# A change to a kernel

A Trainium2 kernel in raw Bass. Each change is traced through the code before it is run; then its result is given, and at the end why.

## The inputs

The reference program's inputs, by name, type and shape:

~~~text
L0_attn_hidden_states: float32 [8, 256, 256]
L0_attn_Wi: float32 [256, 256]
L0_attn_Wf: float32 [256, 256]
L0_attn_Wg: float32 [256, 256]
L0_attn_g_norm_weight: float32 [256]
L0_attn_Wo: float32 [256, 256]
L0_ffn_gate_w: float32 [8, 256]
L0_ffn_router_bias: float32 [8]
L0_ffn_W1: float32 [8, 256, 176]
L0_ffn_W3: float32 [8, 256, 176]
L0_ffn_W2: float32 [8, 176, 256]
L0_ffn_sw1: float32 [352, 256]
L0_ffn_sw3: float32 [352, 256]
L0_ffn_sw2: float32 [256, 352]
L1_attn_Wq: float32 [256, 256]
L1_attn_bq: float32 [256]
L1_attn_Wk: float32 [256, 256]
L1_attn_bk: float32 [256]
L1_attn_Wv: float32 [256, 256]
L1_attn_bv: float32 [256]
L1_attn_Wo: float32 [256, 256]
L1_attn_bo: float32 [256]
L1_ffn_gate_w: float32 [256, 16]
L1_ffn_expert_bias: float32 [16]
L1_ffn_shared_gate_w: float32 [256, 128]
L1_ffn_shared_up_w: float32 [256, 128]
L1_ffn_shared_down_w: float32 [128, 256]
L1_ffn_experts_gate_up: float32 [16, 256, 256]
L1_ffn_experts_down: float32 [16, 128, 256]
~~~

## The kernel

This version passes the check below. Parts that the changes do not touch are left out, as marked.

~~~python
import numpy as np
import concourse.bass as bass
from concourse import mybir
from contextlib import ExitStack
F32 = mybir.dt.float32
F16 = mybir.dt.float16
I32 = mybir.dt.int32
ALU = mybir.AluOpType
ACT = mybir.ActivationFunctionType
AX = mybir.AxisListType
P = 128
D = 256
KD = D // P
# ... lines 14 to 18 left out
NTT = T // P
GT = 4
NG = NTT // GT
GW = GT * P
EPS = 1e-5
HEADS = 4
HD = D // HEADS
# ... lines 26 to 29 left out
class Moe:
    def __init__(self, experts, hidden, shared):
# ... lines 32 to 36 left out
        self.KS = [min(P, shared - k) for k in range(0, shared, P)]
MOE0 = Moe(8, 176, 352)
MOE1 = Moe(16, 128, 128)
MAXE = 16
Q = 32
def macaron_kernel(nc, a, out):
    ctx = ExitStack()
    with ctx:
# ... lines 45 to 48 left out
        X = sb("X", [P, NTT, D])
        XT = sb("XT", [P, KD, T])
        XN = sb("XN", [P, NTT, D])
        Y2 = sb("Y2", [P, NTT, D])
# ... lines 53 to 59 left out
        spare = sb("spare", [P, MOE1.TILES])
        below = {n: sb(n + "_below", [P, m.E]) for n, m in (("f0", MOE0), ("f1", MOE1))}
        region = sb("region", [P, MAXE])
        zeros = sb("zeros", [P, D])
        epsc = sb("epsc", [P, 1])
        unused = sb("unused", [P, 1])
        w13_at = sb("w13", [P, KD * MOE1.E * 2 * MOE1.H])
        w2_at = sb("w2", [P, MOE1.E * D])
        LAYERS = {}
        for n, m in (("f0", MOE0), ("f1", MOE1)):
            w2 = w2_at[:, :].rearrange("p (k e d) -> p k e d", k=len(m.KH), e=m.E)
            LAYERS[n] = dict(
# ... lines 72 to 75 left out
                w2=[w2[0:kp, k] for k, kp in enumerate(m.KH)],
                s1=sb(n + "_s1", [P, KD, m.SH]),
                s3=sb(n + "_s3", [P, KD, m.SH]),
                s2=sb(n + "_s2", [P, len(m.KS), D]),
            )
        hw = {n: sb("h_" + n, [P, KD, D]) for n in ("wf", "wi", "wg", "wo")}
        hnorm = sb("h_norm", [P, KD])
        aw = {n: sb("a_" + n, [P, KD, D]) for n in ("wq", "wk", "wv", "wo")}
        abq = sb("a_bq", [P, KD])
        abk = sb("a_bk", [P, KD])
        abv = sb("a_bv", [P, D])
        abo = sb("a_bo", [P, D])
# ... lines 88 to 145 left out
        xs = [c(D) for _ in range(R)]
# ... lines 147 to 150 left out
        ys = [c(D) for _ in range(R)]
# ... lines 152 to 157 left out
        HTS = 9
        f_HT = c(HTS, GW)
# ... lines 160 to 182 left out
        vv = c(2, BT, D)
# ... lines 184 to 190 left out
        bank = [ctx.enter_context(nc.psum_tensor(f"bank{i}", [P, 512], F32)) for i in range(8)]
        x_rows = nc.dram_tensor("slot_rows", (MAXE * SPACE, D), F32, kind="Internal").ap()
        y_slots = nc.dram_tensor("result_slots", (MOE1.TILES * P, D), F32, kind="Internal").ap()
        y_rows = {n: nc.dram_tensor(n + "_result_rows", (2 * T + L["m"].TILES * P, D), F32, kind="Internal").ap()
                  for n, L in LAYERS.items()}
# ... lines 196 to 200 left out
        for n in ("f0", "h", "f1", "a"):
            if n in LAYERS:
                L = LAYERS[n]
                order.append((n + "_router", [(L["router"][:, :, 0:L["m"].E], a[n + "_router"]), (L["bias"], a[n + "_bias"])]))
                order.append((n + "_shared", [(L["s1"], a[n + "_s1"]), (L["s3"], a[n + "_s3"]), (L["s2"], a[n + "_s2"])]))
                k0 = 0
                w2 = []
                for k, kp in enumerate(L["m"].KH):
                    w2.append((L["w2"][k], a[n + "_w2"][k0:k0 + kp]))
                    k0 += kp
                order.append((n + "_experts", [(L["w13"], a[n + "_w13"])] + w2))
            elif n == "h":
# ... lines 213 to 242 left out
        BY_DVE = {"f0": 2, "f1": 0, "h": GT, "a": 0}
        def stage(number, kind, prev):
# ... lines 245 to 248 left out
            mixes = kind in LAYERS
# ... lines 250 to 252 left out
            if mixes:
                m = LAYERS[kind]["m"]
                nk, tiles = len(m.KS), m.TILES
                totals |= dict(combined1=NTT, slotted=NG, rows_out=16 * 2 * NTT, rl_psum=NG, rl_copied=NG, lg_psum=NG, scored=NG,
                               route=ROUTE_STEPS, both=NG, carried=NG, pos_psum=NG, listed=1, list_psum=1, experts=1, starts=1, closed=1,
                               up=NG * nk, silu=NG * nk, hid=NG * nk, down=NTT, shared_added=NTT)
                if prev is None:
# ... lines 260 to 265 left out
            elif kind == "h":
# ... lines 267 to 275 left out
            got |= {k: [count(f"{k}{q}", n) for q, n in enumerate(each)] for k, each in lists.items()}
            got |= dict(kind=kind, prev=prev, mixes=mixes, nd=nd, x_new=count(f"x_new{number % 2}", NTT))
            return got
        stages, prev = [], None
        kinds = ["f0", "h", "f0", "f1", "a", "f1"]
        for number, kind in enumerate(kinds):
            prev = stage(number, kind, prev)
            stages.append(prev)
        for s, follows in zip(stages, stages[1:] + [None]):
            s["next"] = follows
        EARLY = 2
        def early(s):
            return s["prev"] is not None and s["prev"]["kind"] == "a"
        def logits_bank(s, g):
            return bank[0 if early(s) and g < EARLY else 6]
        def scores_bank(s, g):
            return bank[0][:, P:] if early(s) and g < EARLY else bank[7][:, :]
        def ripe(b, c):
            h = 2 * b + c - 6
            return (h // 4, h % 4) if h >= 0 else (-1, 0)
        out_stored = sem("out_stored")
        def normalised(eng, s, g, t):
            nd = s["nd"]
            if t < nd:
                eng.wait_ge(*s["xn_dve"](nd * g + t + 1))
            else:
                eng.wait_ge(*s["xn_act"]((GT - nd) * g + t - nd + 1))
# ... lines 303 to 311 stand in the diff
        def after(j, n):
            return not known(j) or j >= n
        def rounds(eng, tiles, body, more=0, ahead=None):
            ahead = ahead or (lambda j, n: None)
            turned = (tiles - 2 * R) // R
            rest = 2 * R - 2 + turned * R
            ahead(0, 2 * R - 2)
            for j in range(2 * R - 2):
                body(j, j % R, j // R)
            with eng.Fori(1, turned + 1) as i:
                ahead(R * i + R - 2, R)
                for u in range(R - 2, 2 * R - 2):
                    body(R * i + u, u % R, i + u // R)
            ahead(rest, tiles - rest)
# ... lines 326 to 334 left out
        def _(sp):
# ... lines 336 to 342 left out
            sp.wait_ge(routers_set, len(LAYERS))
# ... lines 344 to 351 left out
            for n, s in enumerate(stages):
                if not s["mixes"]:
                    continue
                tiles = LAYERS[s["kind"]]["m"].TILES
                held = {}
                E = LAYERS[s["kind"]]["m"].E
                if s["prev"] is None:
# ... lines 359 to 364 left out
                def starts(j, n):
                    _, held["rows"] = nc.values_load_multi_w_load_instructions(
# ... lines 367 to 369 left out
                    held["first"] = j if known(j) else R - 2
                def load_rows(j, q, r):
                    row = held["rows"][j - held["first"] if known(j) else (q - held["first"]) % R]
                    if known(j) and j == 0:
                        if s["prev"] is None:
# ... lines 375 to 388 left out
                if s["prev"] is None:
                    for e in range(MAXE):
                        sp.dma_start(x_rows[e * SPACE:(e + 1) * SPACE, :].rearrange("(t p) d -> p t d", p=P),
                                     zeros[:, :].unsqueeze(1).broadcast_to((P, SPACE // P, D))).then_inc(regions_zero, 16)
                if s["kind"] == "f0" and stages[n + 1]["kind"] == "f1":
# ... lines 394 to 399 left out
            sp.wait_ge(out_stored, 16 * 2 * NG)
        @block.gpsimd
        def _(pool):
            for n in LAYERS:
                pool.memset(LAYERS[n]["router"][:, :, :], 0.0).then_inc(routers_set, 1)
            pool.memset(epsc[:, :], EPS).then_inc(eps_set, 1)
            pool.memset(zeros[:, :], 0.0).then_inc(zeros_set, 1)
            def scatter(dst, idx, src, done):
                pool.indirect_dma_start(out=dst, out_offset=bass.IndirectOffsetOnAxis(ap=idx, axis=0),
                                        in_=src, in_offset=None).then_inc(done.sem, 16)
            def in_turn(s, g, t):
                if early(s) and g == 0:
                    pool.wait_ge(*s["prev"]["s_psum"](12 + t))
                elif s["kind"] == "f0":
# ... lines 414 to 422 stand in the diff
                    elif g == 3:
                        pool.wait_ge(*s["up"](1))
            for n, s in enumerate(stages):
                if not s["mixes"]:
                    continue
                tiles = LAYERS[s["kind"]]["m"].TILES
                for g in range(NG):
                    pool.wait_ge(*s["slotted"](g + 1))
                    if n == 2 and g == 0:
                        pool.wait_ge(regions_zero, 16 * MAXE)
                    for i in range(GT * g, GT * (g + 1)):
                        in_turn(s, g, i - GT * g)
                        for k in range(2):
                            scatter(x_rows, slots[:, k, i:i + 1], XN[:, i, :], s["rows_out"])
# ... lines 437 to 441 left out
                if follows and follows["kind"] == "a":
                    pool.wait_ge(*follows["xn_act"](NTT))
                    for g in range(NG):
                        span = slice(GT * g, GT * (g + 1))
                        pool.tensor_tensor(X[:, span, :], X[:, span, :], abo[:, :].unsqueeze(1).broadcast_to((P, GT, D)),
                                           ALU.add).then_inc(follows["bo"].sem, 1)
        @block.scalar
        def _(act):
            act.wait_ge(eps_set, 1)
            act.activation(unused[:, :], epsc[:, :], ACT.Sqrt)
            def stdev(s, g):
                act.wait_ge(*s["aggr"](g + 1))
                act.activation(sd[:, bass.ds(g * GT, GT)], mv[:, bass.ds(g * GT, GT), 1], ACT.Sqrt,
                               bias=epsc[:, :]).then_inc(s["stdev"].sem, 1)
# ... lines 456 to 465 left out
            def copy_pairs(s, g, banks):
                copy_pair(s, g, 0, banks[0])
                copy_pair(s, g, 1, banks[1])
            def copy_xT(s, g, t, banks=2):
                act.wait_ge(*s["xT_psum"](GT * g + t + 1))
                act.activation(XT[:, :, bass.ds((GT * g + t) * P, P)],
                               bank[t % banks][:, 0:D].rearrange("p (k n) -> p k n", k=KD),
                               ACT.Copy).then_inc(s["xT"].sem, 1)
# ... lines 474 to 476 left out
            def score(s, g):
                E = LAYERS[s["kind"]]["m"].E
# ... lines 479 to 482 left out
            def mixture(s):
                L = LAYERS[s["kind"]]
                m = L["m"]
                nk = len(m.KS)
                def shared_silu(n):
                    kp = m.KS[n % nk]
                    act.wait_ge(*s["up"](n + 1))
                    if n >= 2:
                        act.wait_ge(*s["hid"](n - 1))
                    act.activation(f_sg[n % 2][0:kp, :], bank[2 + n % 2][0:kp, :], ACT.Silu).then_inc(s["silu"].sem, 1)
                if not early(s):
                    stdev(s, 0)
                    normalise(s, 0)
                for g in range(EARLY if early(s) else 0, NG):
                    if not (early(s) and g == EARLY):
                        copy_pairs(s, g, (0, 1))
                    if g and nk > 1:
                        shared_silu(2 * g - 2)
                        shared_silu(2 * g - 1)
                    logits(s, g)
                    if nk == 1 and not early(s):
                        score(s, g)
                    if g + 1 < NG:
                        stdev(s, g + 1)
                    if nk > 1 or early(s):
                        score(s, g)
# ... lines 509 to 515 stand in the diff
                    if after(j, 2):
                        act.wait_ge(*s["r_up"](j - 1))
                    act.activation(xsT[q % 2], bank[q % 2][:, 0:D].rearrange("p (k n) -> p k n", k=KD),
                                   ACT.Copy).then_inc(s["r_xT"].sem, 1)
                def silu(j, q, r):
                    act.wait_ge(*s["r_up"](j + 1))
                    if after(j, 2):
                        act.wait_ge(*s["r_hid"](j - 1))
                    act.activation(sg[q % 2][:, 0:m.H], bank[2 + q % 2][:, 0:m.H], ACT.Silu).then_inc(s["r_silu"].sem, 1)
                def y(j, q, r):
                    act.wait_ge(*s["r_down"](j + 1))
                    if after(j, R):
                        act.wait_ge(*s["y_out"][q](16 * r))
                    act.activation(ys[q], bank[6 + q % 2][:, 0:D], ACT.Copy).then_inc(s["r_y"].sem, 1)
                def step(j, q, r):
                    if not known(j) or j < m.TILES:
                        silu(j, q, r)
                    if not known(j) or j + 2 < m.TILES:
                        xT(j + 2, (q + 2) % R, None)
                    if after(j, 2):
                        y(j - 2, (q - 2) % R, r if q >= 2 else r - 1)
# ... lines 537 to 543 stand in the diff
                    for c in range(KD):
                        n = KD * g + c
                        f, i, gate = (bank[2 + (3 * n + k) % 4][:, :] for k in range(3))
                        act.wait_ge(*s["f_psum"](n + 1))
                        if g:
                            act.wait_ge(*s["scan"](n - KD + 1))
                        act.activation(g_keep[c], f, ACT.Sigmoid).then_inc(s["keep"].sem, 1)
                        act.activation(g_in[c], f, ACT.Sigmoid, scale=-1.0).then_inc(s["in_"].sem, 1)
                        act.wait_ge(*s["i_psum"](n + 1))
                        act.activation(g_si[c], i, ACT.Sigmoid).then_inc(s["si"].sem, 1)
                        if c and g + 1 < NG:
                            copy_xT(s, g + 1, 0, banks=1)
                            copy_xT(s, g + 1, 1, banks=1)
                        act.wait_ge(*s["g_psum"](n + 1))
                        if g >= 2:
                            act.wait_ge(*s["ms_psum"](g - 1))
                        act.activation(g_sq[:, g % 2, c, :], gate, ACT.Square).then_inc(s["sq"].sem, 1)
                        if g:
                            act.wait_ge(*s["t"](n - KD + 1))
                        act.activation(g_gw[c], gate, ACT.Copy, scale=hnorm[:, c:c + 1]).then_inc(s["gw"].sem, 1)
                    if g + 1 < NG:
                        copy_xT(s, g + 1, 2, banks=1)
                        copy_xT(s, g + 1, 3, banks=1)
                def mean_squares(half):
                    act.wait_ge(*s["ms_psum"](2 * half + 2))
                    act.activation(g_ms[:, 2 * GT * half:2 * GT * (half + 1)], bank[1][:, 2 * GT * half:2 * GT * (half + 1)],
                                   ACT.Sqrt, scale=1.0 / D, bias=epsc[:, :]).then_inc(s["ms"].sem, 1)
                def second(g):
                    for c in range(KD):
                        n = KD * g + c
                        act.wait_ge(*s["scan"](n + 1))
# ... lines 575 to 584 stand in the diff
                    if g + 2 < NG:
                        stdev(s, g + 2)
                    if g == 2:
                        mean_squares(0)
                    second(g)
                mean_squares(1)
            def attention(s):
                follows = s["next"]
                def queries(b, side):
                    act.wait_ge(*s["q_psum"](b + 1))
                    for c in range(KD):
                        act.activation(qT[:, side, c, :], bank[1][:, c * S:(c + 1) * S], ACT.Identity,
                                       bias=abq[:, c:c + 1]).then_inc(s["q"].sem, 1)
                def keys(b, side):
# ... lines 599 to 664 left out
            for s in stages:
                if s["mixes"]:
                    mixture(s)
                elif s["kind"] == "h":
# ... lines 669 to 672 left out
        def _(pe):
            loaded(pe, "const")
            def transpose_x(s, g, t, banks=2):
                i = GT * g + t
                normalised(pe, s, g, t)
                if i >= banks:
                    pe.wait_ge(*s["xT"](i - banks + 1))
                for k in range(KD):
                    last = pe.transpose(bank[t % banks][:, k * P:(k + 1) * P], XN[:, i, k * P:(k + 1) * P], ident[:, :])
                last.then_inc(s["xT_psum"].sem, 1)
# ... lines 683 to 689 left out
            def transpose_pairs(s, g, banks):
                for h in range(2):
                    if g:
                        pe.wait_ge(*s["xT"](2 * (g - 1) + h + 1))
                    transpose_pair(s, g, h, banks[h])
            def logits(s, g):
                L = LAYERS[s["kind"]]
                pe.wait_ge(*s["xT"](2 * (g + 1)))
                for k in range(KD):
                    for t in range(GT):
                        last = pe.matmul(logits_bank(s, g)[t * Q:(t + 1) * Q, 0:P], L["router"][:, k, :],
# ... lines 701 to 706 left out
            def logits_back(s, g):
                pe.wait_ge(*s["rl_copied"](g + 1))
                if early(s) and g == EARLY:
                    pe.wait_ge(*s["prev"]["x_new"](NTT))
                if g:
                    placed(s, g)
                pe.transpose(scores_bank(s, g)[:, 0:P], lgT, ident[:, :]).then_inc(s["lg_psum"].sem, 1)
            def positions(s, g):
                E = LAYERS[s["kind"]]["m"].E
                pe.wait_ge(*s["both"](g + 1))
                pos = scores_bank(s, g)[:, P:P + (GT + 1) * E]
                marks = f_m16[:, g, 0:(GT + 1) * E]
                pe.matmul(pos, before16[:, :], marks, start=True, stop=False, skip_group_check=True)
                for i in range(GT):
                    n = GT - i
                    last = pe.matmul(pos[:, (i + 1) * E:].rearrange("p (t e) -> p t e", e=E), ones16[:, :],
# ... lines 723 to 728 stand in the diff
                E, nk = m.E, len(m.KS)
                def shared_up(n):
                    g, c = n // nk, n % nk
                    kp = m.KS[c]
                    if n >= 2:
                        pe.wait_ge(*s["hid"](n - 1))
                    for w, b in ((L["s1"], 2), (L["s3"], 4)):
                        for k in range(KD):
# ... lines 737 to 755 stand in the diff
                    for k in range(2):
                        last = pe.transpose(bank[7][0:1, (2 + k) * P:(3 + k) * P], f_list[:, k:k + 1], ident[:, :])
                    last.then_inc(s["list_psum"].sem, 1)
                def slot_tokens():
                    pe.wait_ge(*s["marks"](2))
                    pe.wait_ge(*s["r_hT"](MAP_STEP - 2))
                    for k in range(2):
                        for i in range(NTT):
                            last = pe.matmul(map_bank[:, 2 * P + k * m.TILES:2 * P + (k + 1) * m.TILES], f_lo16[k][:, i, :],
                                             f_tok16[k][:, i, 0:m.TILES], start=(i == 0), stop=(i == NTT - 1))
                    last.then_inc(s["map_psum"].sem, 1)
                for g in range(EARLY if early(s) else 0, NG):
                    if not (early(s) and g == EARLY):
                        transpose_pairs(s, g, (0, 1))
                    if g and nk > 1:
                        shared_up(2 * g - 1)
                        positions(s, g - 1)
                    if g == 0:
                        loaded(pe, s["kind"] + "_router")
# ... lines 775 to 798 stand in the diff
                    shared_up(2)
                    shared_up(3)
                def xT(j, q, r):
                    pe.wait_ge(*s["row_in"][q](16 * (r + 1)))
                    if after(j, 2):
                        pe.wait_ge(*s["r_xT"](j - 1))
                    for k in range(KD):
                        last = pe.transpose(bank[q % 2][:, k * P:(k + 1) * P], xs[q][:, k * P:(k + 1) * P], ident[:, :])
                    last.then_inc(s["r_xT_psum"].sem, 1)
                chosen = {}
                def experts(j):
                    n = min(2 * R, m.TILES - j)
                    _, got = nc.values_load_multi_w_load_instructions(
                        f_eid[0:1, j:j + n], engines=(mybir.EngineType.PE,), min_val=0, max_val=E - 1,
# ... lines 813 to 815 left out
                def up(j, q, r):
# ... lines 817 to 820 left out
                    for k in range(KD):
                        last = pe.matmul(bank[2 + q % 2][:, 0:2 * m.H], xsT[q % 2][:, k, :],
                                         L["w13"][:, k, bass.ds(e, 1), :], start=(k == 0), stop=(k == KD - 1))
                    last.then_inc(s["r_up"].sem, 1)
                def hid(j, q, r):
# ... lines 826 to 830 left out
                    for k, kp in enumerate(m.KH):
                        last = pe.transpose(bank[4 + q % 2][0:kp, k * P:(k + 1) * P],
                                            hh[q % 2][:, k * kp:(k + 1) * kp], ident[:, :])
                    last.then_inc(s["r_hT_psum"].sem, 1)
                def down(j, q, r):
# ... lines 836 to 839 left out
                    for k, kp in enumerate(m.KH):
                        last = pe.matmul(bank[6 + q % 2][:, 0:D], hT[q % 2][0:kp, k, :],
                                         L["w2"][k][:, bass.ds(e, 1), :], start=(k == 0), stop=(k == len(m.KH) - 1))
                    last.then_inc(s["r_down"].sem, 1)
                def step(j):
# ... lines 845 to 847 left out
                    if j < m.TILES:
                        up(j, q, None)
                    if j % (2 * R) == 2 * R - 3 and j + 3 < m.TILES:
                        experts(j + 3)
                    if j + 2 < m.TILES:
                        xT(j + 2, (q + 2) % R, (j + 2) // R)
                    if 1 <= j <= m.TILES:
                        hid(j - 1, (q - 1) % R, None)
                    if j >= 2:
                        down(j - 2, (q - 2) % R, None)
                loaded(pe, s["kind"] + "_experts")
                pe.wait_ge(*s["experts"](1))
                experts(0)
                xT(0, 0, 0)
                xT(1, 1, 0)
# ... lines 863 to 877 stand in the diff
                        n = KD * g + c
                        for k, (w, psum) in enumerate((("wf", s["f_psum"]), ("wi", s["i_psum"]), ("wg", s["g_psum"]))):
                            m = 3 * n + k
                            if m >= 4:
                                pe.wait_ge(*(s["in_"], s["t1"], s["gw"])[(m - 4) % 3]((m - 4) // 3 + 1))
                            for kk in range(KD):
                                last = pe.matmul(bank[2 + m % 4][:, :], hw[w][:, kk, c * P:(c + 1) * P],
                                                 XT[:, kk, g * GW:(g + 1) * GW], start=(kk == 0), stop=(kk == KD - 1))
                            last.then_inc(psum.sem, 1)
                            if g + 1 < NG and c and k:
                                transpose_x(s, g + 1, 2 * k - 2, banks=1)
                                transpose_x(s, g + 1, 2 * k - 1, banks=1)
                        if c == 0 and g:
                            squares(g - 1)
# ... lines 892 to 900 left out
                def project_out(g):
                    pe.wait_ge(*s["t"](KD * (g + 1)))
                    for t in range(GT):
# ... lines 904 to 906 left out
                        for c in range(KD):
                            last = pe.matmul(bank[6 + t % 2][:, 0:D], g_t[:, g % 2, c, t * P:(t + 1) * P], hw["wo"][:, c, :],
# ... lines 909 to 911 left out
                pe.wait_ge(*s["prev"]["shared_added"](NTT))
# ... lines 913 to 919 left out
            def attention(s):
                follows = s["next"]
# ... lines 922 to 939 left out
                def values(b, side):
# ... lines 941 to 945 left out
                    for t in range(BT):
                        for k in range(KD):
                            last = pe.matmul(bank[7][:, t * D:(t + 1) * D], XT[:, k, (BT * b + t) * P:(BT * b + t + 1) * P],
                                             aw["wv"][:, k, :], start=(k == 0), stop=(k == KD - 1))
                    last.then_inc(s["v_psum"].sem, 1)
                def scores(b, c, side):
                    if c == 0:
                        pe.wait_ge(*s["k"](KD * (b + 1)))
                    if b == 0 and c == 0:
                        pe.wait_ge(*s["prev"]["shared_added"](NTT))
# ... lines 956 to 987 left out
                def project_out(b, side):
# ... lines 989 to 993 left out
                    for t in range(BT):
                        for c in range(KD):
                            last = pe.matmul(bank[7][:, t * D:(t + 1) * D], fT[:, side, c, t * P:(t + 1) * P],
# ... lines 997 to 1043 left out
            for s in stages:
                if s["mixes"]:
                    mixture(s)
                elif s["kind"] == "h":
# ... lines 1048 to 1051 left out
        def _(dve):
            def constants():
                loaded(dve, "const")
                for n in LAYERS:
                    below_region(n)
                dve.tensor_scalar(region[:, :], iota[:, 0:MAXE], float(SPACE), None, ALU.mult).then_inc(numbers_set, 1)
                dve.tensor_copy(tokens[:, :], tokens16[:, :]).then_inc(numbers_set, 1)
                dve.wait_ge(numbers_set, 2 + len(LAYERS))
            def below_region(n):
                E = LAYERS[n]["m"].E
                dve.tensor_scalar(below[n][:, :], iota[:, 0:E], float(E), None, ALU.subtract).then_inc(numbers_set, 1)
            def shared_add(s, g):
                for h in range(2):
                    dve.wait_ge(*s["down"](GT * g + 2 * (h + 1)))
                    for t in (2 * h, 2 * h + 1):
                        i = GT * g + t
                        dve.scalar_tensor_tensor(X[:, i, :], down_bank(s, g, h)[:, t % 2 * D:(t % 2 + 1) * D], 0.5, X[:, i, :],
# ... lines 1069 to 1076 stand in the diff
                    for i in (2 * u, 2 * u + 1):
                        dve.scalar_tensor_tensor(X[:, i, :], XN[:, i, :], wts[:, 0, i:i + 1], X[:, i, :],
                                                 ALU.mult, ALU.add).then_inc(s["combined1"].sem, 1)
                    for i in (2 * u, 2 * u + 1):
                        dve.wait_ge(*s["combined1"](i + 1))
                        dve.scalar_tensor_tensor(X[:, i, :], Y2[:, i, :], wts[:, 1, i:i + 1], X[:, i, :],
                                                 ALU.mult, ALU.add).then_inc(s["x_new"].sem, 1)
            def taken(s, g):
                if s["prev"] is None:
                    dve.wait_ge(x_in[g], 16)
                else:
                    if s["prev"]["mixes"]:
                        combine(s["prev"], g)
                    dve.wait_ge(*s["prev"]["x_new"](GT * (g + 1)))
            def statistics(s, first, end):
# ... lines 1092 to 1118 left out
            def routing(s):
                L = LAYERS[s["kind"]]
                m = L["m"]
                E, nk, NT = m.E, len(m.KS), m.TILES
# ... lines 1123 to 1138 left out
                def choose(g, first=True, second=True):
                    span = slice(GT * g, GT * (g + 1))
                    if first:
# ... lines 1142 to 1145 left out
                        chain(dve.tensor_tensor(sel, by_expert(f_score, g),
                                                L["bias"][:, :].unsqueeze(1).broadcast_to((P, GT, E)), ALU.add))
# ... lines 1148 to 1173 left out
                def tile_lists():
# ... lines 1175 to 1177 left out
                    if s["prev"] is None:
# ... lines 1179 to 1196 left out
                def weights():
# ... lines 1198 to 1202 left out
                    if s["kind"] == "f0":
# ... lines 1204 to 1256 left out
                def shared_hidden(first, end):
                    for n in range(first, end):
                        g, c = n // nk, n % nk
                        kp = m.KS[c]
                        dve.wait_ge(*s["silu"](n + 1))
                        if n >= HTS:
                            dve.wait_ge(*s["down"](GT * ((n - HTS) // nk + 1)))
                        dve.tensor_tensor(f_HT[0:kp, n % HTS, :], f_sg[n % 2][0:kp, :], bank[4 + n % 2][0:kp, :],
                                          ALU.mult).then_inc(s["hid"].sem, 1)
                return dict(steps=steps, choose=choose, place=place, tile_lists=tile_lists, copy_lists=copy_lists,
                            weights=weights, close_slots=close_slots, split_slots=split_slots, mark=mark,
                            copy_map=copy_map, rows=rows, shared_hidden=shared_hidden)
            ahead = {}
            def mixture(s):
                L = LAYERS[s["kind"]]
                m = L["m"]
                nk, NT = len(m.KS), m.TILES
# ... lines 1274 to 1276 left out
                copy_map, rows, shared_hidden = (r[k] for k in ("copy_map", "rows", "shared_hidden"))
# ... lines 1278 to 1283 left out
                if not early(s):
                    arrive(0)
                    if s["prev"] is None:
                        constants()
                    finish(0)
                if nk > 1:
                    for g in range(NG):
# ... lines 1291 to 1294 left out
                        if g:
                            shared_hidden(2 * g - 2, 2 * g)
                            place(g - 1)
                        if g + 1 < NG:
                            finish(g + 1)
                    choose(NG - 1)
                    shared_hidden(2 * NG - 2, 2 * NG)
                else:
                    for g in range(EARLY if early(s) else 0, NG):
                        if g + 1 < NG:
                            arrive(g + 1)
                            if early(s):
                                finish(g + 1)
                        choose(g)
                        if g + 1 < NG:
                            if not early(s):
                                finish(g + 1)
                            place(g)
# ... lines 1313 to 1326 stand in the diff
                    close_slots()
                    split_slots()
                    shared_hidden(1, 2)
                    copy_lists()
                    mark(0, 0, NTT)
                    shared_hidden(2, NG)
                def hid(j, q, r):
                    dve.wait_ge(*s["r_silu"](j + 1))
                    if after(j, 2):
                        dve.wait_ge(*s["r_hT_psum"](j - 1))
                    dve.tensor_tensor(hh[q % 2][:, 0:m.H], sg[q % 2][:, 0:m.H], bank[2 + q % 2][:, m.H:2 * m.H],
                                      ALU.mult).then_inc(s["r_hid"].sem, 1)
                def hidT(j, q, r):
                    dve.wait_ge(*s["r_hT_psum"](j + 1))
                    if after(j, 2):
                        dve.wait_ge(*s["r_down"](j - 1))
                    for k, kp in enumerate(m.KH):
                        last = dve.tensor_copy(hT[q % 2][0:kp, k, :], bank[4 + q % 2][0:kp, k * P:(k + 1) * P])
                    last.then_inc(s["r_hT"].sem, 1)
                def step(j, q, r):
                    if known(j) and j == MAP_STEP:
                        copy_map()
                    if after(j, 1):
                        hidT(j - 1, (q - 1) % R, None)
                    if not known(j) or j < NT:
                        hid(j, q, r)
                    if known(j) and j < 4:
                        mark(1, 4 * j, 4 * (j + 1))
# ... lines 1355 to 1364 stand in the diff
                    for c in range(KD):
                        n = KD * g + c
                        dve.wait_ge(*s["si"](n + 1))
                        dve.tensor_tensor(g_t1[c], g_si[c], bank[2 + (3 * n + 1) % 4][:, :], ALU.mult).then_inc(s["t1"].sem, 1)
                        dve.wait_ge(*s["t1"](n + 1))
                        dve.tensor_tensor(g_t1[c], g_t1[c], g_in[c], ALU.mult).then_inc(s["t2"].sem, 1)
                        dve.wait_ge(*s["t2"](n + 1))
                        for b in range(GW // S):
                            seq = slice(b * S, (b + 1) * S)
                            last = dve.tensor_tensor_scan(g_o[c][:, seq], g_keep[c][:, seq], g_t1[c][:, seq], 0.0,
                                                          ALU.mult, ALU.add)
                        last.then_inc(s["scan"].sem, 1)
                def back(g):
                    for c in range(KD):
# ... lines 1379 to 1386 left out
                def output_scales(half):
                    span = slice(2 * GT * half, 2 * GT * (half + 1))
                    dve.wait_ge(*s["ms"](half + 1))
                    dve.reciprocal(g_rms[:, span], g_ms[:, span]).then_inc(s["rms"].sem, 1)
                    dve.wait_ge(*s["rms"](half + 1))
                def add_out(s, g):
                    for i in range(GT * g, GT * (g + 1)):
                        dve.wait_ge(*s["o_psum"](i + 1))
                        dve.scalar_tensor_tensor(X[:, i, :], bank[6 + i % 2][:, 0:D], g_rms[:, i:i + 1], X[:, i, :],
# ... lines 1396 to 1414 left out
            def attention(s):
                loaded(dve, "a")
                follows = s["next"]
                r = ahead["routing"] = routing(follows)
                def values(b, side):
# ... lines 1420 to 1422 left out
                    dve.tensor_tensor(vv[:, side], bank[7][:, :].rearrange("p (t d) -> p t d", t=BT),
                                      abv[:, :].unsqueeze(1).broadcast_to((P, BT, D)), ALU.add).then_inc(s["v"].sem, 1)
# ... lines 1425 to 1446 left out
                def add_out(b):
                    dve.wait_ge(*s["o_psum"](b + 1))
                    dve.wait_ge(*s["bo"](BT * b // GT + 1))
                    for t in range(BT):
                        x = X[:, BT * b + t, :]
                        dve.tensor_tensor(x, bank[7][:, t * D:(t + 1) * D], x, ALU.add).then_inc(s["x_new"].sem, 1)
                def step(b, side):
                    for c in range(KD):
# ... lines 1455 to 1466 left out
                        elif c == 0 and b >= 2 and g + 1 <= EARLY:
# ... lines 1468 to 1497 left out
            for s in stages:
                if s["mixes"]:
                    mixture(s)
                elif s["kind"] == "h":
# ... lines 1502 to 1506 left out
def constants():
    k = np.arange(P)
    return {
# ... lines 1510 to 1515 left out
        "spare": (2 * T + 1 + k[:, None] + P * np.arange(MOE1.TILES)[None, :]).astype(np.float32),
    }
def kernel(**inputs):
# ... lines 1519 to 1529 left out
    arrays["x"] = np.ascontiguousarray(v["L0_attn_hidden_states"].reshape(T, D))
    f0, f1, h, at = "L0_ffn_", "L1_ffn_", "L0_attn_", "L1_attn_"
    arrays["f0_router"] = on_partitions(v[f0 + "gate_w"].T)
    arrays["f0_bias"] = np.broadcast_to(v[f0 + "router_bias"], (P, MOE0.E)).copy()
    arrays["f0_w13"] = on_partitions(np.concatenate([v[f0 + "W1"], v[f0 + "W3"]], axis=2).transpose(1, 0, 2))
    arrays["f0_w2"] = np.ascontiguousarray(v[f0 + "W2"].transpose(1, 0, 2))
    arrays["f0_s1"] = on_partitions(v[f0 + "sw1"].T)
    arrays["f0_s3"] = on_partitions(v[f0 + "sw3"].T)
    arrays["f0_s2"] = rows(v[f0 + "sw2"].T)
    arrays["f1_router"] = on_partitions(v[f1 + "gate_w"])
    arrays["f1_bias"] = np.broadcast_to(v[f1 + "expert_bias"], (P, MOE1.E)).copy()
    arrays["f1_w13"] = on_partitions(v[f1 + "experts_gate_up"].transpose(1, 0, 2))
    arrays["f1_w2"] = np.ascontiguousarray(v[f1 + "experts_down"].transpose(1, 0, 2))
    arrays["f1_s1"] = on_partitions(v[f1 + "shared_gate_w"])
    arrays["f1_s3"] = on_partitions(v[f1 + "shared_up_w"])
    arrays["f1_s2"] = rows(v[f1 + "shared_down_w"])
# ... lines 1546 to 1552 left out
    arrays["a_bv"] = np.broadcast_to(v[at + "bv"], (P, D)).copy()
    arrays["a_bo"] = np.broadcast_to(v[at + "bo"], (P, D)).copy()
# ... lines 1555 to 1557 left out
    out = nc.dram_tensor("out_x", (T, D), F32, kind="ExternalOutput").ap()
    macaron_kernel(nc, args, out)
    r = _run(nc, [{"in_" + n: x for n, x in arrays.items()}], core_ids=[0])
    return r.results[0]["out_x"].reshape(B, S, D)
~~~

## The check

Each version is built for the chip and then run in the instruction-level simulator with its race detector on. The run must end, and the outputs must be finite and agree with the reference within bounds. A version can fail by a data race, a semaphore race, a deadlock, NaN or inf, wrong values, a read of memory that it has not written, or a refusal by the build. The simulator fills memory that was never written with NaN and refuses most reads of bytes that still belong to an earlier tile. The race detector takes semaphore waits and drains, with what follows from them, as order. Queue order serves between TensorE's matmuls and transposes, except in the row-tile case below; on another engine it does not order a compute instruction's write after an earlier compute instruction's read, whatever the distance. It also counts as data races, when nothing orders them, two engines on one PSUM bank and 32-partition quadrant, reads included; two matmuls from different row tiles of one tiling mode into one bank and quadrant; and two Pool instructions in which different Q7 cores both read or both write the same 16 partitions, the cores being counted from each operand's start partition. A wait on an engine's compute instruction covers its earlier compute instructions. Most reads of SBUF or PSUM bytes last written under another tensor's name are refused, padding included.

## Change 1, to the kernel above

~~~diff
--- before.py
+++ after.py
@@ -303,9 +303,14 @@
         MAP_STEP = 5
         map_bank = bank[4 + (MAP_STEP - 1) % 2]
         HELD = {"f0": 2, "f1": 0}
-        HELD_UP = {len(MOE0.KS): 11, len(MOE1.KS): NG}
+        def spread(s):
+            return s["kind"] == "f0" and s["next"]["kind"] == "f1"
+        def held_up(s):
+            return NG if s["kind"] == "f1" else 8 if spread(s) else 11
         def down_bank(s, g, half):
             held = g - HELD[s["kind"]]
+            if spread(s) and held >= 0:
+                return bank[2 + held + 2 * half]
             return bank[(6, 7)[half] if held < 0 or held % 2 == 0 else (2, 4)[half]]
         def known(j):
             return isinstance(j, int)
@@ -414,9 +419,9 @@
                     if g in (1, 2) and t == 0:
                         pool.wait_ge(*s["lg_psum"](g + 2))
                     elif g == 3 and t == 0:
-                        pool.wait_ge(*s["up"](9))
+                        pool.wait_ge(*s["up"](8 if spread(s) else 9))
                     elif g == 3 and t == 2:
-                        pool.wait_ge(*s["down"](GT))
+                        pool.wait_ge(*s["down"](2 if spread(s) else GT))
                 elif t == 2:
                     if g in (1, 2) and not (early(s) and g == 2):
                         pool.wait_ge(*s["lg_psum"](g + 2))
@@ -509,7 +514,7 @@
                     if g + 1 < NG:
                         normalise(s, g + 1)
                 made_already = 2 * NG - 2 if nk > 1 else 0
-                for n in range(made_already, HELD_UP[nk]):
+                for n in range(made_already, held_up(s)):
                     shared_silu(n)
                 def xT(j, q, r):
                     act.wait_ge(*s["r_xT_psum"](j + 1))
@@ -537,7 +542,7 @@
                 xT(0, 0, 0)
                 xT(1, 1, 0)
                 rounds(act, m.TILES, step, more=2)
-                for n in range(HELD_UP[nk], NG * nk):
+                for n in range(held_up(s), NG * nk):
                     shared_silu(n)
             def recurrence(s):
                 def first(g):
@@ -575,10 +580,11 @@
                         if g:
                             act.wait_ge(*s["t"](n - KD + 1))
                         act.activation(g_so[c], g_o[c], ACT.Sigmoid).then_inc(s["so"].sem, 1)
+                act.activation(unused[:, :], epsc[:, :], ACT.Sqrt)
                 loaded(act, "h")
                 stdev(s, 0)
                 for t in range(GT):
-                    copy_xT(s, 0, t, banks=1)
+                    copy_xT(s, 0, t, banks=2)
                 stdev(s, 1)
                 for g in range(NG):
                     first(g)
@@ -723,6 +729,22 @@
                                      marks[:, i * E:(i + 1) * E].unsqueeze(1).broadcast_to((P, n, E)),
                                      start=False, stop=(i == GT - 1), skip_group_check=True)
                 last.then_inc(s["pos_psum"].sem, 1)
+            def shared_down(s, g):
+                L = LAYERS[s["kind"]]
+                m = L["m"]
+                nk = len(m.KS)
+                pe.wait_ge(*s["hid"](nk * (g + 1)))
+                for h in range(2):
+                    if g >= HELD[s["kind"]] + 2:
+                        pe.wait_ge(*s["shared_added"](GT * (g - 2) + 2 * (h + 1)))
+                    elif 0 < g < HELD[s["kind"]]:
+                        pe.wait_ge(*s["shared_added"](GT * (g - 1) + 2 * (h + 1)))
+                    for t in (2 * h, 2 * h + 1):
+                        for c, kp in enumerate(m.KS):
+                            last = pe.matmul(down_bank(s, g, h)[:, t % 2 * D:(t % 2 + 1) * D],
+                                             f_HT[0:kp, (g * nk + c) % HTS, t * P:(t + 1) * P],
+                                             L["s2"][0:kp, c, :], start=(c == 0), stop=(c == nk - 1))
+                        last.then_inc(s["down"].sem, 1)
             def mixture(s):
                 L = LAYERS[s["kind"]]
                 m = L["m"]
@@ -737,19 +759,6 @@
                             last = pe.matmul(bank[b + n % 2][0:kp, :], w[:, k, c * P:c * P + kp],
                                              XT[:, k, g * GW:(g + 1) * GW], start=(k == 0), stop=(k == KD - 1))
                     last.then_inc(s["up"].sem, 1)
-                def shared_down(g):
-                    pe.wait_ge(*s["hid"](nk * (g + 1)))
-                    for h in range(2):
-                        if g >= HELD[s["kind"]] + 2:
-                            pe.wait_ge(*s["shared_added"](GT * (g - 2) + 2 * (h + 1)))
-                        elif 0 < g < HELD[s["kind"]]:
-                            pe.wait_ge(*s["shared_added"](GT * (g - 1) + 2 * (h + 1)))
-                        for t in (2 * h, 2 * h + 1):
-                            for c, kp in enumerate(m.KS):
-                                last = pe.matmul(down_bank(s, g, h)[:, t % 2 * D:(t % 2 + 1) * D],
-                                                 f_HT[0:kp, (g * nk + c) % HTS, t * P:(t + 1) * P],
-                                                 L["s2"][0:kp, c, :], start=(c == 0), stop=(c == nk - 1))
-                            last.then_inc(s["down"].sem, 1)
                 def tile_lists():
                     pe.wait_ge(*s["listed"](1))
                     placed(s, NG)
@@ -775,24 +784,28 @@
                     logits(s, g)
                     if g == 0:
                         loaded(pe, s["kind"] + "_shared")
-                        if s["prev"] is not None and s["prev"]["mixes"]:
-                            pe.wait_ge(*s["prev"]["shared_added"](NTT))
                     if nk > 1:
                         shared_up(2 * g)
                     logits_back(s, g)
                     if nk == 1:
+                        if s["prev"]["mixes"] and HELD["f0"] + g < NG:
+                            shared_down(s["prev"], HELD["f0"] + g)
                         positions(s, g)
                 if nk > 1:
                     shared_up(2 * NG - 1)
                     positions(s, NG - 1)
-                    shared_up(2 * NG)
+                    if not spread(s):
+                        shared_up(2 * NG)
                     tile_lists()
                     pe.wait_ge(*s["experts"](1))
-                    shared_down(0)
-                    shared_up(2 * NG + 1)
-                    shared_up(2 * NG + 2)
-                    shared_down(1)
+                    shared_down(s, 0)
+                    if not spread(s):
+                        shared_up(2 * NG + 1)
+                        shared_up(2 * NG + 2)
+                    shared_down(s, 1)
                 else:
+                    if s["prev"]["mixes"]:
+                        pe.wait_ge(*s["prev"]["shared_added"](NTT))
                     shared_up(0)
                     shared_up(1)
                     tile_lists()
@@ -863,15 +876,16 @@
                 for j in range(m.TILES + 2):
                     step(j)
                 pe.wait_ge(*s["r_y"](m.TILES))
-                for n in range(HELD_UP[nk], NG * nk):
+                for n in range(held_up(s), NG * nk):
                     shared_up(n)
-                for g in range(HELD[s["kind"]], NG):
-                    shared_down(g)
+                if not spread(s):
+                    for g in range(HELD[s["kind"]], NG):
+                        shared_down(s, g)
             def recurrence(s):
                 loaded(pe, "h")
                 def transpose_group(g):
                     for t in range(GT):
-                        transpose_x(s, g, t, banks=1)
+                        transpose_x(s, g, t, banks=2)
                 def project(g):
                     pe.wait_ge(*s["xT"](GT * (g + 1)))
                     for c in range(KD):
@@ -1069,8 +1083,12 @@
                                                  ALU.mult, ALU.add).then_inc(s["shared_added"].sem, 1)
             def combine(s, g):
                 late = 0 if s is stages[-1] else 1
-                if g == late:
-                    shared_add(s, NG - 1)
+                if spread(s):
+                    if g >= HELD["f0"]:
+                        shared_add(s, g)
+                elif g == late:
+                    for held in range(HELD["f0"] if s["kind"] == "f0" else NG - 1, NG):
+                        shared_add(s, held)
                 dve.wait_ge(*s["shared_added"](GT * (g + 1)))
                 for u in (2 * g, 2 * g + 1):
                     dve.wait_ge(*s["y_in"][u](32))
@@ -1313,14 +1331,17 @@
                 place(NG - 1)
                 tile_lists()
                 if nk > 1:
-                    shared_hidden(2 * NG, 2 * NG + 1)
+                    if not spread(s):
+                        shared_hidden(2 * NG, 2 * NG + 1)
                     copy_lists()
                     close_slots()
                     split_slots()
                     shared_add(s, 0)
-                    shared_hidden(2 * NG + 1, 2 * NG + 2)
+                    if not spread(s):
+                        shared_hidden(2 * NG + 1, 2 * NG + 2)
                     mark(0, 0, NTT)
-                    shared_hidden(2 * NG + 2, 2 * NG + 3)
+                    if not spread(s):
+                        shared_hidden(2 * NG + 2, 2 * NG + 3)
                     shared_add(s, 1)
                 else:
                     shared_hidden(0, 1)
@@ -1355,10 +1376,11 @@
                     if known(j) and j == MAP_STEP:
                         rows()
                 rounds(dve, NT, step, more=1)
-                shared_hidden(HELD_UP[nk], NG * nk)
                 weights()
-                for g in range(HELD[s["kind"]], NG - 1):
-                    shared_add(s, g)
+                shared_hidden(held_up(s), NG * nk)
+                if nk == 1:
+                    for g in range(NG - 1):
+                        shared_add(s, g)
                 assert steps[0] == ROUTE_STEPS, steps
             def recurrence(s):
                 def front(g):
~~~

### Trace

1. Hunks in order.
- `HELD_UP` becomes `held_up(s)`. `spread(s)` is new, and `down_bank` gains banks 2 to 5 for spread stages.
- Pool `in_turn`: the thresholds on `up` and `down`.
- ACT: the ranges of `shared_silu`.
- ACT recurrence: an extra Sqrt into `unused`, and group 0 copied from banks 0 and 1.
- PE: `shared_down(s, g)` is hoisted. In a spread stage groups 2 and 3 move into the next stage's loop, and the wait on `shared_added(NTT)` moves after that loop.
- PE: ups 8 to 10 move behind the rounds. Group 0 of the recurrence transposes into two banks.
- DVE: `combine` makes the held `shared_add`s, `weights()` precedes the late `shared_hidden`, and the early `shared_hidden`s are skipped.

2. Which stages. The order is f0, h, f0, f1, a, f1. `spread` holds only for stage 2. It tests the kind first, so stage 5, with no next stage, never reads `["next"]["kind"]`. The f0 layer has nk = 3 (128, 128, 96). The old 11 = 2·NG+3 agrees with NG = 4, so there are 12 ups and 16 downs. Stages 3 and 5 have a `prev`, so `s["prev"]["mixes"]` is legal there; stage 5's is false.

3. Counts in stage 2. PE issues up 0, then 1,2, 3,4, 5,6, then 7: eight before the rounds, matching `held_up` = 8. ACT runs silu 0..5 in the loop and `range(6, 8)` after it. DVE runs hid 0..7. Groups 0 and 1 need `hid(3)` and `hid(6)`, both reached. After the rounds PE runs up 8..11, ACT silu 8..11 and DVE hid 8..11, 12 each. Pool's `up(8)` is met by the eighth up. Its `down(2)` is met inside `shared_down(s, 0)`, which waits for `experts(1)`; no printed line makes that depend on the late scatters. No cycle is seen.

4. Does round `up(0)` overwrite bank 2 before silu 6 has read it? The waits inside `up` are left out, but round `xT` copies follow silu 6 and 7 on ACT. The ups must consume `xsT`, so the order passes through ACT. DVE reads shared banks 4 and 5 before its round hids, and PE transposes into those banks from `hh`, which DVE makes later. This is the relation held with n = 9 and 10 before.

5. After the rounds, up(8) writes banks 2 and 4. `r_y(m.TILES)` covers ACT's reads of banks 2, 3, 6 and 7. The last round down consumes the last `hT`, made by DVE after its reads of banks 2 to 5. Up(n) then waits `hid(n-1)`: 7, 8, 9, 10. Hidden 9 to 11 reuse `f_HT` slots 0 to 2 after `down(4)`, reached before the rounds. Hidden 8 uses slot 8, still fresh.

6. The moved downs. At g = 0 of stage 3 PE issues `shared_down(s["prev"], 2)` with `pe.wait_ge(*s["hid"](9))`. The target is `bank[2 + held + 2 * half]`, so banks 2 and 4. Up 10 also wrote banks 2 and 4, and its readers are silu 10 and hid 10, counted only by `hid(11)`. Is the wait too small? PE has already issued `transpose_pairs(s, 0, ...)` and `logits_back` of stage 3. With `BY_DVE["f1"]` = 0 that group's XN comes from ACT, behind `aggr(1)` of stage 3, a DVE instruction later in the queue than `shared_hidden(8, 12)`. The logits also wait for `xT(2)`, an ACT copy after silu 11. A wait on an engine's compute instruction covers its earlier compute instructions, so both readers are covered. The suspicion closes. Group 3 waits `hid(12)` outright and uses banks 3 and 5.

7. Do those banks stay untouched until added? Stage 3's loop uses banks 0 and 1 for XT, 6 for logits and 7 for scores and positions. Banks 2 to 5 are next written by `shared_up(0)` and `shared_up(1)`, after `pe.wait_ge(*s["prev"]["shared_added"](NTT))`. Banks 6 and 7 were last read by round `y` copies, covered by `r_y`. The Trainium skill's PSUM page names bank and quadrant as the collision unit. DVE's add on bank 2 meets no PE write there.

8. Deadlock over stage 3. DVE's loop runs arrive(g+1), choose(g), finish(g+1), place(g).
- Combine 0 and 1 need `shared_added` 4 and 8, made in stage 2.
- At g = 1, arrive(2) waits `down(12)`. PE issued that at its g = 0, before `positions(0)`.
- At g = 2, arrive(3) waits `down(16)`. PE issues it at its g = 1 after `logits_back(1)`, which needs ACT's copies and place(0), already behind DVE.
- place(1) needs `positions(1)`, after group 3's downs, which need only `hid(12)`.
- `shared_added(16)` is then reached before PE's wait after g = 3.

No cycle.

9. Operands across the boundary. `L["s2"]` is `f0_s2`, a buffer of its own, not the shared `w2` storage. Held `f_HT` data are slots 6, 7, 8 and 0, 1, 2. Stage 3 rewrites slots from 0 in `shared_hidden(0, 1)`, behind `silu(1)`, behind up 0, which PE issues after all the old downs. The scratch layout itself is left out; both stages use the same mixture names.

10. Stage 0 is not spread. DVE drops `shared_add(2)` from the mixture, and `combine` at g = late = 1 runs groups 2 and 3. Combine 0 and 1 need only 4 and 8. PE's downs 2 and 3 go to banks 6,7 and 2,4 and wait on no `shared_added`. The recurrence's wait for 16 already depended on the add at g = 1, so it now needs one more add at the same place. For f1 stages `range(NG - 1, NG)` equals the old add, and `range(NG - 1)` equals the old range from 0.

11. Recurrence banks. Tiles 0..3 go to banks 0, 1, 0, 1; tile 2 waits `xT(1)`, tile 3 `xT(2)`, and ACT reads `bank[t % 2]`. Later groups use `banks=1` on both sides, tile 4 waiting `xT(4)`. Bank 1 next takes the squares, after `project(1)` has waited `xT(8)`. The previous stage's bank 1 reads end before `r_y`.

12. The extra Sqrt writes `unused`, as the start of ACT did. The earlier write is covered by many round trips through PE. `epsc` is set.

13. `weights()` before `shared_hidden`: its body is left out. f1 already ran it straight after the rounds, because its late hidden range was empty. The lost silu wait ordered ACT and the shared ups, which no printed line ties to `wts`.

14. Weighing. No printed line gives a cycle, a short count or an unordered access. The riskiest new access is the write of banks 2 and 4 under `hid(9)`. It closes through stage 3's `normalised` and `xT` waits, which follow `shared_hidden(8, 12)` and silu 11. What remains is left-out code: the SP loads, `placed` and `weights`. The forecast is a pass.

Verdict before the run: it passes the check (chance of passing: 82 in 100).

### Result

The version passed the check. It also gave the right result on a Trainium2 chip.

## Why change 1 passed

A near version deadlocked:

~~~text
DeadlockException: Deadlock detected!
simulate(): machine quiescent with 28 timeline(s) still parked — deadlock:
  core 0 I-13703: parked on SemWait { wait: SyncWait { sync_type: semaphore, id: 157, ant_name: Some("r_silu"), wait_mode: sem_ge_imm, wait_value: Some(40), wait_reg: None }, receive_overhead_ns: 7 }
  core 0 I-15848: parked on SemWait { wait: SyncWait { sync_type: semaphore, id: 129, ant_name: Some("rows_out"), wait_mode: sem_ge_imm, wait_value: Some(1024), wait_reg: None }, receive_overhead_ns: 0 }
[cut]
~~~

From that version to this one:

~~~diff
--- before.py
+++ after.py
@@ -420,7 +420,7 @@
                         pool.wait_ge(*s["lg_psum"](g + 2))
                     elif g == 3 and t == 0:
-                        pool.wait_ge(*s["up"](9))
+                        pool.wait_ge(*s["up"](8 if spread(s) else 9))
                     elif g == 3 and t == 2:
-                        pool.wait_ge(*s["down"](GT))
+                        pool.wait_ge(*s["down"](2 if spread(s) else GT))
                 elif t == 2:
                     if g in (1, 2) and not (early(s) and g == 2):
@@ -581,4 +581,5 @@
                             act.wait_ge(*s["t"](n - KD + 1))
                         act.activation(g_so[c], g_o[c], ACT.Sigmoid).then_inc(s["so"].sem, 1)
+                act.activation(unused[:, :], epsc[:, :], ACT.Sqrt)
                 loaded(act, "h")
                 stdev(s, 0)
@@ -1376,6 +1377,6 @@
                         rows()
                 rounds(dve, NT, step, more=1)
+                weights()
                 shared_hidden(held_up(s), NG * nk)
-                weights()
                 if nk == 1:
                     for g in range(NG - 1):
~~~

The easiest break is in the Pool scatters of the spread f0 stage. Its ups 8 to 10 moved behind the rounds: `if not spread(s): shared_up(2 * NG)` skips the ninth, and `for n in range(held_up(s), NG * nk)` issues it only after `pe.wait_ge(*s["r_y"](m.TILES))`. Only eight ups come before the rounds.

The near version still had `pool.wait_ge(*s["up"](9))` before group 3's scatters. The ninth up needs the rounds to finish, the rounds need the rows that group 3 scatters, and those scatters wait for the ninth up: a cycle.

The message fits. One instruction is parked on `rows_out` at 1024. That is likely this stage, since each mixture adds 16·2·16 = 512 and it is f0's second. Another is parked on `r_silu` at 40, likely DVE's first round `hid`. The list is cut, and the Pool wait is not among the lines printed.

`8 if spread(s) else 9` breaks the cycle, because the eighth up is issued before `tile_lists()` and the rounds.

The other differences do not explain the deadlock. `down(GT)` could also be met before the rounds, because `shared_down(s, 0)` issues all four downs there. Moving `weights()` and adding the Sqrt change only what comes after the rounds or in the recurrence.

The rule, a wait must not need work queued behind its own consumer, comes from the code.

The trace in hindsight. Step 3 decided it: it counted eight ups before the rounds and matched them to Pool's `up(8)`, the very count the near version missed. It did not spell out the cycle that `up(9)` would make. Step 14 named `hid(9)` on banks 2 and 4 as the riskiest access; step 6's closing of that holds, by stage 3's XN coming after `shared_hidden(8, 12)`.

Steps 4, 9 and 13 leaned on left-out lines (the waits in `up`, the scratch layout, the body of `weights`). The result settles those doubts for the simulator, and the chip's right result is reported separately.

To carry over. When producer instructions are moved behind a loop, recount every other engine's wait on their semaphore, and check that no wait feeding that loop still asks for an increment now issued after it.
